# A change to a kernel

A Trainium2 kernel in raw Bass. Each change is traced through the code before it is run; then its result is given, and at the end why.

## The inputs

From the reference program:

~~~python
kernel_name = 'mk_flamingo_gated_d2_seqx_r8_758f5d'
~~~

The reference program's inputs, by name, type and shape:

~~~text
x: float32 [8, 128, 256]
ctx_2048: float32 [8, 128, 256]
g_xattn: float32 [2]
g_ffn: float32 [2]
L0_xattn_Wq: float32 [256, 256]
L0_xattn_Wk: float32 [256, 256]
L0_xattn_Wv: float32 [256, 256]
L0_ffn_gate_w: float32 [8, 256]
L0_ffn_W: float32 [256, 256]
L0_ffn_atoms: float32 [64, 2048]
L0_ffn_expert_atom_weights: float32 [8, 64]
L0_ffn_importance: float32 [8, 2048]
L0_ffn_mask_idx: int32 [2048]
L1_xattn_context_lens: int32 [1]
L1_xattn_Wq: float32 [256, 256]
L1_xattn_bq: float32 [256]
L1_xattn_gq: float32 [256]
L1_xattn_Wk: float32 [256, 256]
L1_xattn_bk: float32 [256]
L1_xattn_gk: float32 [256]
L1_xattn_Wv: float32 [256, 256]
L1_xattn_bv: float32 [256]
L1_xattn_Wk_img: float32 [256, 256]
L1_xattn_bk_img: float32 [256]
L1_xattn_gk_img: float32 [256]
L1_xattn_Wv_img: float32 [256, 256]
L1_xattn_bv_img: float32 [256]
L1_xattn_Wo: float32 [256, 256]
L1_xattn_bo: float32 [256]
L1_ffn_w_gate_up: float32 [2048, 256]
L1_ffn_w_down: float32 [256, 1024]
~~~

## The kernel

This version passes the check below. Parts that the changes do not touch are left out, as marked.

~~~python
from contextlib import ExitStack
import concourse.bass as bass
from concourse import mybir
F32 = mybir.dt.float32
F16 = mybir.dt.float16
BF16 = mybir.dt.bfloat16
I32 = mybir.dt.int32
U32 = mybir.dt.uint32
ALU = mybir.AluOpType
ACT = mybir.ActivationFunctionType
AX = mybir.AxisListType
P = 128
B, N, D = 8, 128, 256
KD = D // P
H0, DH0 = 32, 8
H1, DH1 = 16, 16
E, A, NS = 8, 64, 2048
NCH = NS // P
FF = 1024
LN_EPS, RMS_EPS, Q_EPS = 1e-5, 1e-6, 1e-5
ROUND = 1.5 * 2.0 ** 23
# ... lines 22 to 28 stand in the diff
a_s_pe a_exp a_pv_pe a_ot a_otok_pe a_rd a_att a_x
t_eq t_eqm t_cnt t_int t_new t_soft t_softact t_smt_pe t_smt t_dt_pe t_sig t_sigact t_wt
t_piece t_sum_pe t_vals t_zero t_zeroed t_stage t_scattered t_loaded b_table
# ... lines 32 to 38 stand in the diff
""".split()
class Tile:
    def __init__(self, pair, parity):
        self.pair, self.p = pair, parity
        self.b = pair * 2 + parity
        self.first = isinstance(pair, int) and self.b == 0
    def later(self, n):
        q = self.p + n
        return Tile(self.pair + q // 2, q % 2)
# ... lines 48 to 55 left out
def after(eng, sem, value):
    if not isinstance(value, int) or value > 0:
        eng.wait_ge(sem, value)
def wait_alone(eng, sem, value, s):
    eng.wait_ge(sem, value)
    eng.sem_inc(s["passed"], 1)
def strided(view, dims):
    return bass.AP(tensor=view.tensor, offset=view.offset, ap=[list(view.ap[0])] + [list(d) for d in dims])
def spread(dram, n):
    return bass.AP(tensor=dram.tensor, offset=dram.offset, ap=[[0, P], [1, n]])
def build(nc, x, ctx_t, g_xattn, g_ffn, a_wq, a_wkv, b_gate, b_w, b_atoms, b_eaw, b_imp, b_idx,
          c_wq, c_wkv, c_bqk, c_bv, c_gq, c_gk, c_wo, c_bo, d_wgu, d_wd, out):
    stack = ExitStack()
    with stack:
        def sb(name, shape, dt=F32):
            return stack.enter_context(nc.sbuf_tensor(name, shape, dt))
        s = {n: stack.enter_context(nc.semaphore(n)) for n in SEMAPHORES}
        pair = [stack.enter_context(nc.psum_tensor(f"banks{2 * i}_{2 * i + 1}", [P, 1024], F32)) for i in range(4)]
        bank = [pair[i // 2][:, (i % 2) * 512:(i % 2 + 1) * 512] for i in range(8)]
        def banks(first):
            return pair[first // 2][:, :]
        X = sb("X", [P, B, D])
        id32 = sb("id32", [P, P])
        id16 = sb("id16", [P, P], F16)
        idbf = sb("idbf", [P, P], BF16)
# ... lines 81 to 104 left out
        qs = [sb(f"qs{p}", [P, 8, P], F16) for p in range(2)]
        ks = [sb(f"ks{p}", [P, 8, P], F16) for p in range(2)]
        ve = [sb(f"ve{p}", [P, H0 * 32]) for p in range(2)]
        probs = [sb(f"probs{h}", [P, 16 * P]) for h in range(2)]
# ... lines 109 to 114 left out
        same_below = sb("same_below", [P, NS], BF16)
# ... lines 116 to 138 left out
        wb = sb("wb", [P, KD, D])
        gw = sb("gw", [P, KD, E])
        dw = sb("dw", [P, KD, E, D])
# ... lines 142 to 150 left out
        wqc = sb("wqc", [P, KD, D])
        wkvc = sb("wkvc", [P, KD, 2 * D])
        woc = sb("woc", [P, KD, D])
        bqk = sb("bqk", [P, 2 * D])
# ... lines 155 to 171 stand in the diff
        wgu = sb("wgu", [P, KD * 2 * FF])
        wd = sb("wd", [P, 8 * D])
        wgu_q = sb("wgu_q", [P, KD * 2 * FF], BF16)
        wd_q = sb("wd_q", [P, 8 * D], BF16)
# ... lines 176 to 189 left out
        xqt = [sb(f"xqt{p}", [P, KD, P], BF16) for p in range(2)]
# ... lines 191 to 198 left out
        def _(sp):
            sp.dma_start(X[:, 0:2, :], x[0:2].rearrange("b n d -> n b d")).then_inc(s["x_first"], 16)
            sp.dma_start(wqa[:, :, :], a_wq.rearrange("(k p) o -> p k o", p=P)).then_inc(s["wa_loaded"], 16)
# ... lines 202 to 206 left out
            sp.dma_start(wkva[:, :, :], a_wkv.rearrange("(k p) o -> p k o", p=P)).then_inc(s["wkv_loaded"], 16)
            load_ct(Tile(0, 1), 0)
            sp.dma_start(X[:, 2:B, :], x[2:B].rearrange("b n d -> n b d")).then_inc(s["x_rest"], 16)
# ... lines 210 to 213 left out
            sp.dma_start(wgu[:, :].rearrange("p (k o) -> p k o", k=KD), d_wgu.rearrange("(k p) o -> p k o", p=P)).then_inc(s["wgu_loaded"], 16)
# ... lines 215 to 220 left out
            sp.dma_start(woc[:, :, :], c_wo.rearrange("(k p) o -> p k o", p=P)).then_inc(s["wc_loaded"], 16)
            sp.dma_start(bqk[:, :], spread(c_bqk, 2 * D)).then_inc(s["cvec_loaded"], 16)
            sp.dma_start(bv[:, :], spread(c_bv, D)).then_inc(s["cvec_loaded"], 16)
# ... lines 224 to 230 left out
            sp.dma_start(table[:, :].rearrange("p (k n) -> p k n", k=KD),
                         scratch[0:D * D, :].rearrange("(k p n) e -> p k (n e)", p=P, k=KD)).then_inc(s["t_loaded"], 16)
# ... lines 233 to 235 left out
            with sp.Fori(0, B) as b:
                sp.wait_ge(s["d_out"], b + 1)
                sp.dma_start(out[b], X[:, b, :]).then_inc(s["stored"], 16)
            sp.wait_ge(s["stored"], 16 * B)
        @block.gpsimd
        def _(gp):
            gp.memset(id32[:, :], 0.0).then_inc(s["const_ready"], 1)
            gp.memset(ones[:, :], 1.0).then_inc(s["const_ready"], 1)
            gp.wait_ge(s["const_ready"], 2)
            gp.affine_select(out=id32[:, :], in_=id32[:, :], compare_op=ALU.not_equal, fill=1.0, base=0,
                             pattern=[[-1, P]], channel_multiplier=1).then_inc(s["const_ready"], 1)
            gp.memset(neghalf[:, :], -0.5)
            gp.memset(eps[:, 0:1], LN_EPS)
            gp.memset(eps[:, 1:2], D * RMS_EPS).then_inc(s["const_ready"], 1)
            gp.wait_ge(s["const_ready"], 4)
            gp.tensor_copy(id16[:, :], id32[:, :]).then_inc(s["const_ready"], 1)
            gp.tensor_copy(idbf[:, :], id32[:, :]).then_inc(s["const_ready"], 1)
            def ln_rstd(stage, t):
                T = stage * B + t.b
                gp.wait_ge(s["ln_mv"], T + 1)
                gp.tensor_tensor(veps[:, :], mv[:, 1:2], eps[:, 0:1], ALU.add).then_inc(s["ln_veps"], 1)
                gp.wait_ge(s["ln_veps"], T + 1)
                gp.tensor_tensor(rstd[:, :], veps[:, :], neghalf[:, 0:1], ALU.pow).then_inc(s["ln_rstd"], 1)
            def low_parts(t, hi, norm, done, width):
                reps = D // width
                q3 = qkn[:, 0:D].rearrange("p (h d) -> p h d", d=width).unsqueeze(2).broadcast_to([P, reps, 2, width])
                k3 = qkn[:, D:2 * D].rearrange("p (h d) -> p h d", d=width).unsqueeze(2).broadcast_to([P, reps, 2, width])
# ... lines 263 to 265 left out
                gp.tensor_tensor(q4[:, :, 2:4, :], q3, q4[:, :, 0:2, :], ALU.subtract).then_inc(s[done], 1)
                gp.wait_ge(s[hi], 2 * t.b + 2)
                gp.tensor_tensor(k4[:, :, 1:4:2, :], k3, k4[:, :, 0:3:2, :], ALU.subtract).then_inc(s[done], 1)
            def scatter(j):
# ... lines 270 to 273 left out
                gp.indirect_dma_start(out=scratch, out_offset=bass.IndirectOffsetOnAxis(ap=stage_idx[:, 0:1], axis=0),
                                      in_=stage_val[:, :], in_offset=None, compute_op=ALU.add)\
# ... lines 276 to 278 left out
            gp.iota(iota8[:, :], pattern=[[1, 8]], base=0, channel_multiplier=0, allow_small_or_imprecise_dtypes=True)
            gp.iota(dump[:, :], pattern=[[0, NCH]], base=D * D, channel_multiplier=1, allow_small_or_imprecise_dtypes=True)
            gp.memset(below[:, :], 0.0).then_inc(s["const_ready"], 1)
            gp.wait_ge(s["const_ready"], 7)
            gp.affine_select(out=below[:, :], in_=below[:, :], compare_op=ALU.is_gt, fill=1.0, base=1,
                             pattern=[[1, P]], channel_multiplier=-1).then_inc(s["const_ready"], 1)
            gp.memset(table[:, :], 0.0).then_inc(s["t_zero"], 1)
# ... lines 286 to 291 stand in the diff
                    ln_rstd(0, t.later(2))
                    if not t.first:
                        scatter(chunk)
                if ahead >= 1:
# ... lines 296 to 300 left out
                    scatter(0)
                elif ahead >= 2:
                    scatter(chunk + 1)
                    scatter(chunk + 2)
# ... lines 305 to 310 stand in the diff
            over_batches(gp, batch_b)
            def rms_c(t):
                gp.wait_ge(s["c_sq"], 2 * t.b + 2)
                gp.tensor_tensor(ssce[:, :], ssc[:, :], eps[:, 1:2].broadcast_to([P, 2]), ALU.add).then_inc(s["c_sse"], 1)
# ... lines 315 to 319 left out
            low_parts(Tile(0, 0), "c_hi", "c_norm", "c_lo", DH1)
            rms_c(Tile(0, 1))
            def batch_c(t, ahead):
                if ahead >= 1:
                    low_parts(t.later(1), "c_hi", "c_norm", "c_lo", DH1)
# ... lines 325 to 331 left out
            def batch_d(t, ahead):
# ... lines 333 to 335 left out
                gp.tensor_scalar(hr, hid, hm[:, 2:3], ROUND, ALU.mult, ALU.add).then_inc(s["d_hround"], 1)
            over_batches(gp, batch_d)
        @block.scalar
        def _(act):
# ... lines 340 to 342 left out
            act.dma_start(idx_col[:, :], b_idx.rearrange("(c p) -> p c", p=P), allow_slow_non_contiguous=True).then_inc(s["idx_loaded"], 16)
            act.dma_start(idx_row, spread(b_idx, NS)).then_inc(s["idx_loaded"], 16)
            act.dma_start(gains[:, 0:2], spread(g_xattn, 2)).then_inc(s["small_loaded"], 16)
            act.dma_start(gains[:, 2:4], spread(g_ffn, 2)).then_inc(s["small_loaded"], 16)
# ... lines 347 to 350 left out
            def square_a(t):
# ... lines 352 to 355 left out
                act.activation(qk_raw, QKA[:, :], ACT.Copy).then_inc(s["a_raw"], 1)
            def copy_v_a(t):
                act.wait_ge(s["kv_pe"], t.b + 1)
                after(act, s["a_pv_pe"], 2 * t.b - 2)
                for R, nr in ((0, 3), (1, 3), (2, 2)):
                    src = strided(XVA[:, 96 * R:], [[32, nr], [8, 4], [1, 8]])
                    dst = strided(ve[t.p][:, 384 * R:], [[137, nr], [32, 4], [1, 8]])
# ... lines 363 to 373 left out
            def copy_qs(t, ready, src, done):
                act.wait_ge(s[ready], t.b + 1)
                act.activation(qs[t.p][:, :, :].rearrange("p w n -> p (w n)"), src, ACT.Copy).then_inc(s[done], 1)
            def exp_a(t, step):
                half, pair = step // 2, step % 2
                act.wait_ge(s["a_s_pe"], 4 * t.b + step + 1)
                act.activation(probs[half][:, pair * 1024:(pair + 1) * 1024], banks(2 * pair), ACT.Exp,
                               scale=float(DH0) ** 0.5 * ROOT_UNIT ** 2).then_inc(s["a_exp"], 1)
            def copy_ot(t):
                act.wait_ge(s["a_pv_pe"], 2 * t.b + 2)
                after(act, s["a_otok_pe"], t.b)
                act.activation(ots[:, :], OTA[:, 0:384], ACT.Copy).then_inc(s["a_ot"], 1)
            t0, t1 = Tile(0, 0), Tile(0, 1)
# ... lines 387 to 390 left out
            act.activation(sig[:, :], imp[:, :], ACT.Exp, scale=-1.0).then_inc(s["t_sigact"], 1)
            square_a(t0)
            act.wait_ge(s["ve_ready"], 3)
# ... lines 394 to 396 left out
            act.wait_ge(s["small_loaded"], 32)
# ... lines 398 to 401 left out
            def gate_exp(t):
                act.wait_ge(s["b_gate"], GATE * t.b + 3)
                act.activation(gsm[:, 1:2], gsm[:, 0:1], ACT.Exp).then_inc(s["b_exp"], 1)
# ... lines 405 to 433 left out
            def below_mask(t):
                act.wait_ge(s["w_tern"], 2 * t.b + 1)
                for i, (w, n) in enumerate(((wgu, 512), (wd, 256))):
                    at = slice(512 * i, 512 * i + n)
                    act.activation(sgn[:, at], w[:, bass.ds(t.b * n, n)], ACT.Sign, bias=wlim[:, i, 0:1]).then_inc(s["w_sign"], 1)
                    act.wait_ge(s["w_sign"], 2 * t.b + i + 1)
                    act.activation(neg[:, at], sgn[:, at], ACT.Relu, scale=-1.0).then_inc(s["w_mask"], 1)
            act.wait_ge(s["w_scale"], 5)
            below_mask(t0)
            def square_c(t):
                act.wait_ge(s["c_qkb"], t.b + 1)
                after(act, s["c_sq"], 2 * t.b)
                for i in range(2):
                    act.activation(junk[:, i * D:(i + 1) * D], qkn_raw[:, i * D:(i + 1) * D], ACT.Square,
                                   accum_out=ssc[:, i:i + 1]).then_inc(s["c_sq"], 1)
            qkn_raw = sq
            def batch_b(t, ahead):
# ... lines 451 to 453 left out
                    below_mask(t.later(1))
                else:
                    copy_xt(2, t0, bank[7][:, 0:256])
# ... lines 457 to 478 stand in the diff
            def batch_c(t, ahead):
                exp_c(t, 0)
                if ahead >= 1:
                    high_parts(t.later(1), ("c_norm", 2 * t.later(1).b + 2), DH1, "c_stk_pe", "c_hi")
# ... lines 483 to 494 stand in the diff
                    copy_ont(t.later(-1))
            over_batches(act, batch_c)
            def copy_xqt(t):
                act.wait_ge(s["d_xqt_pe"], t.b + 1)
                act.activation(xqt[t.p][:, :, :].rearrange("p k n -> p (k n)"), bank[4][:, :].bitcast(BF16)[:, 0:256],
                               ACT.Copy).then_inc(s["d_xqt"], 1)
            def tanh_d(t, h):
# ... lines 502 to 504 left out
                act.activation(th[:, h * 512:(h + 1) * 512], bank[2 * h][:, :], ACT.Tanh, scale=alpha[t.p][:, 1:2])\
                   .then_inc(s["d_th"], 1)
            def ints_d(t):
                act.wait_ge(s["d_hround"], t.b + 1)
                after(act, s["d_hqt_pe"], t.b)
                act.activation(hq[:, :], hr, ACT.Copy, bias=-ROUND).then_inc(s["d_hq"], 1)
            def copy_hqt(t):
                act.wait_ge(s["d_hqt_pe"], t.b + 1)
                after(act, s["d_down_pe"], t.b)
                act.activation(hqt[:, :, :].rearrange("p k n -> p (k n)"), bank[5][:, :].bitcast(BF16), ACT.Copy)\
# ... lines 515 to 519 left out
            copy_xqt(t1)
# ... lines 521 to 532 left out
        def _(pe):
            mm, tr = nc.tensor.matmul, nc.tensor.transpose
            t0, t1 = Tile(0, 0), Tile(0, 1)
# ... lines 536 to 566 left out
            def scores_a(t, step):
# ... lines 568 to 572 left out
                for g in range(4):
                    for j in range(2):
                        h4 = 2 * pair + j
                        rows = slice(32 * h4, 32 * h4 + 32)
# ... lines 577 to 600 left out
            pe.wait_ge(s["const_ready"], 3)
            xn_a(t0)
            pe.wait_ge(s["wa_loaded"], 16)
            pe.wait_ge(s["wkv_loaded"], 16)
            qkv_a(t0)
            pe.wait_ge(s["t_soft"], 3)
            tr(OTA[0:A, 256:256 + E], eaw_soft[:, :], id32[0:E, 0:E]).then_inc(s["t_smt_pe"], 1)
# ... lines 608 to 613 left out
            pe.wait_ge(s["const_ready"], 6)
# ... lines 615 to 673 left out
            mm(bank[5][:, 0:2], ones[:, :], wsum[:, :], start=True, stop=True).then_inc(s["w_sum_pe"], 1)
            pe.wait_ge(s["b_table"], 2 * KD)
# ... lines 676 to 682 left out
            def v_c(t):
                pe.wait_ge(s[f"ct_loaded{t.p}"], 16 * (B // 2) + t.pair * 16 + 16)
                after(pe, s["c_ot"], t.b - 1)
                project(bank[6][:, 0:D], ct[t.p], lambda k: wkvc[:, k, D:2 * D]).then_inc(s["kv_pe"], 1)
            def q_c(t):
                pe.wait_ge(s["ln_xt"], 2 * B + t.b + 1)
                project(bank[7][:, 0:D], xt[t.p], lambda k: wqc[:, k, :]).then_inc(s["c_qk_pe"], 1)
            def batch_b(t, ahead):
# ... lines 691 to 704 left out
                    logits(t.later(1))
                else:
                    q_c(t0)
                experts(t, 3)
# ... lines 709 to 757 stand in the diff
                pe.wait_ge(s["c_on"], t.b + 1)
                for k in range(KD):
                    last = tr(bank[7][:, k * P:(k + 1) * P], on[:, k * P:(k + 1) * P], id32[:, :])
                last.then_inc(s["c_ont_pe"], 1)
            def out_c(t):
                pe.wait_ge(s["c_ont"], t.b + 1)
                project(bank[7][:, 0:D], ont, lambda k: woc[:, k, :]).then_inc(s["c_wo_pe"], 1)
            stack_q_c(t0)
            pe.wait_ge(s["w_scale"], 3)
            stack_k_c(t0)
            k_c(t1)
            xn_c(t1)
            q_c(t1)
# ... lines 771 to 782 stand in the diff
                    xn_c(t.later(2))
# ... lines 784 to 805 stand in the diff
            def turn_xq(t):
                pe.wait_ge(s["d_xq"], t.b + 1)
                after(pe, s["d_xqt"], t.b)
                for k in range(KD):
                    last = tr(bank[4][:, :].bitcast(BF16)[:, k * P:(k + 1) * P], xq[:, k * P:(k + 1) * P], idbf[:, :])
                last.then_inc(s["d_xqt_pe"], 1)
            def up(t):
                pe.wait_ge(s["d_xqt"], t.b + 1)
                for h in range(2):
                    after(pe, s["d_h"], 2 * t.b + h - 1)
                    for part in range(2):
                        for k in range(KD):
                            at = k * 2 * FF + part * FF + h * 512
                            last = mm(bank[2 * h + part][:, :], xqt[t.p][:, k, :], wgu_q[:, at:at + 512],
                                      start=(k == 0), stop=(k == KD - 1))
                    last.then_inc(s["d_up_pe"], 1)
            def turn_hq(t):
                pe.wait_ge(s["d_hq"], t.b + 1)
                after(pe, s["d_hqt"], t.b)
                for k in range(8):
                    last = tr(bank[5][:, :].bitcast(BF16)[:, k * P:(k + 1) * P], hq[:, k * P:(k + 1) * P], idbf[:, :])
                last.then_inc(s["d_hqt_pe"], 1)
            def down(t):
                pe.wait_ge(s["d_hqt"], t.b + 1)
                after(pe, s["d_out"], t.b)
                for k in range(8):
# ... lines 832 to 838 stand in the diff
            t7 = Tile(3, 1)
            turn_out_c(t7)
            turn_on(t7)
# ... lines 842 to 851 left out
        def _(v):
            t0, t1 = Tile(0, 0), Tile(0, 1)
            def row(t):
                return X[:, bass.ds(t.b, 1), :].rearrange("p a d -> p (a d)")
# ... lines 856 to 860 left out
            def normalise(stage, t):
# ... lines 862 to 865 left out
                v.tensor_scalar(xn[:, :], row(t), mv[:, 0:1], rstd[:, 0:1], ALU.subtract, ALU.mult)\
                 .then_inc(s["ln_xn"], 1)
            def layer_norm(stage, t):
                measure(stage, t)
                normalise(stage, t)
            def by_head(view, h, d):
                return view.rearrange("p (h d) -> p h d", d=d)
            def sums_a(t):
                v.wait_ge(s["a_sq"], t.b + 1)
                v.tensor_reduce(ss[:, :], by_head(sq[:, :], 2 * H0, DH0), AX.X, ALU.add).then_inc(s["a_ss"], 1)
            def root_a(t):
                R = ROOT * t.b
# ... lines 878 to 880 left out
                v.tensor_scalar(a, ss[:, :], float(DH0) * RMS_EPS, None, ALU.add).then_inc(s["a_rs"], 1)
                v.wait_ge(s["a_rs"], R + 1)
                v.tensor_scalar(y.bitcast(I32), a.bitcast(I32), -0.5, float(0x5F3759DF), ALU.mult, ALU.add).then_inc(s["a_rs"], 1)
                for i in range(2):
# ... lines 885 to 889 left out
                    v.scalar_tensor_tensor(h, other, -10.0 / 3.0, other, ALU.add, ALU.mult).then_inc(s["a_rs"], 1)
                    v.wait_ge(s["a_rs"], R + 4 * i + 5)
                    v.scalar_tensor_tensor(h if i else other, h, 5.0, y, ALU.add, ALU.mult).then_inc(s["a_rs"], 1)
                    y, other = other, y
            def norm_a(t):
# ... lines 895 to 897 left out
                v.tensor_tensor(by_head(qkn[:, :], 2 * H0, DH0), by_head(qk_raw, 2 * H0, DH0),
                                rs[:, :].unsqueeze(2).broadcast_to([P, 2 * H0, DH0]), ALU.mult).then_inc(s["a_qkn"], 1)
            def copy_ks(t, ready, src, done):
                v.wait_ge(s[ready], t.b + 1)
                v.tensor_copy(ks[t.p][:, :, :].rearrange("p w n -> p (w n)"), src).then_inc(s[done], 1)
            def output_a(t):
# ... lines 904 to 906 left out
                v.reciprocal(strided(rd[:, 24:], [[1, 4], [4, 2]]),
                             strided(OTA[:, 264:], [[32, 4], [9, 2]])).then_inc(s["a_rd"], 1)
# ... lines 909 to 915 left out
                v.scalar_tensor_tensor(row(t), att[:, :], tg[:, 0:1], row(t), ALU.mult, ALU.add).then_inc(s["a_x"], 1)
            v.memset(ve[0][:, :], 0.0).then_inc(s["ve_ready"], 1)
            v.memset(ve[1][:, :], 0.0).then_inc(s["ve_ready"], 1)
            v.wait_ge(s["ve_ready"], 2)
# ... lines 920 to 922 left out
            last.then_inc(s["ve_ready"], 1)
            def softmax_of_atoms():
                v.wait_ge(s["atoms_loaded"], 48)
                v.tensor_reduce(eaw_max[:, :], eaw[:, :], AX.X, ALU.max, negate=True).then_inc(s["t_soft"], 1)
                v.wait_ge(s["t_softact"], 1)
                v.reciprocal(eaw_max[:, :], eaw_sum[:, :]).then_inc(s["t_soft"], 1)
# ... lines 929 to 932 left out
            def sigmoid():
                v.wait_ge(s["t_sigact"], 1)
                v.tensor_scalar(rest[:, :], sig[:, :], 1.0, None, ALU.add).then_inc(s["t_sig"], 1)
                v.wait_ge(s["t_sig"], 1)
                v.reciprocal(imp[:, :], rest[:, :]).then_inc(s["t_sig"], 1)
            def compare_positions():
                v.wait_ge(s["idx_loaded"], 32)
                v.tensor_tensor(same[:, :].rearrange("p (c n) -> p c n", c=NCH), idx_row.rearrange("p (c n) -> p c n", c=NCH),
                                idx_col[:, :].unsqueeze(2).broadcast_to([P, NCH, P]), ALU.is_equal).then_inc(s["t_eq"], 1)
# ... lines 942 to 947 left out
                v.scalar_tensor_tensor(rowid[:, :], cf[:, :], float(D), rf[:, :], ALU.mult, ALU.add).then_inc(s["t_new"], 1)
            def weighted_values():
# ... lines 950 to 955 left out
                v.tensor_tensor(rest[:, :], wt[:, :], piece[0][:, :], ALU.subtract).then_inc(s["t_piece"], 1)
# ... lines 957 to 962 left out
            def number_rows():
# ... lines 964 to 976 left out
                v.tensor_tensor(cf[:, :], rf[:, :], rowid[:, :], ALU.add).then_inc(s["t_new"], 1)
                v.wait_ge(s["t_new"], 7)
                v.tensor_copy(newid[:, :], cf[:, :]).then_inc(s["t_new"], 2)
            def merge_table(k, half):
# ... lines 981 to 985 left out
                v.tensor_tensor(dw[:, k, of, :], by_e[:, of, :], wb[:, k, :].unsqueeze(1).broadcast_to([P, E // 2, D]),
                                ALU.add).then_inc(s["b_table"], 1)
            def choose(t):
# ... lines 989 to 994 left out
                v.tensor_tensor(gsm[:, 0:1], m8[:, 1:2], m8[:, 0:1], ALU.subtract).then_inc(s["b_gate"], 1)
                v.max_index(i8[:, :], m8[:, :], l8[:, :]).then_inc(s["b_gate"], 1)
            def gates(t):
                G = GATE * t.b
                v.wait_ge(s["b_exp"], t.b + 1)
                v.tensor_scalar(gsm[:, 2:3], gsm[:, 1:2], 1.0, None, ALU.add).then_inc(s["b_gate"], 1)
# ... lines 1001 to 1003 left out
                v.reciprocal(gsm[:, 3:4], gsm[:, 2:3]).then_inc(s["b_gate"], 1)
# ... lines 1005 to 1007 left out
                v.scalar_tensor_tensor(oh[:, 0, :], iota8[:, :], i2[:, 0:1], oh[:, 1, :], ALU.is_equal, ALU.add).then_inc(s["b_gate"], 1)
# ... lines 1009 to 1011 left out
            v.wait_ge(s["x_first"], 16)
# ... lines 1013 to 1023 left out
            v.wait_ge(s["x_rest"], 16)
            v.wait_ge(s["tanh_done"], 1)
            def batch_a(t, ahead):
# ... lines 1027 to 1047 left out
                if ahead == 0:
# ... lines 1049 to 1056 left out
                    v.tensor_reduce(wsum[:, :], wabs[:, :, :], AX.X, ALU.add).then_inc(s["w_sum"], 2)
            over_batches(v, batch_a)
            output_a(Tile(3, 1))
            def ternary(t):
                for i, (w, wq, n) in enumerate(((wgu, wgu_q, 512), (wd, wd_q, 256))):
                    v.wait_ge(s["w_mask"], 2 * t.b + i + 1)
                    v.scalar_tensor_tensor(wq[:, bass.ds(t.b * n, n)], w[:, bass.ds(t.b * n, n)], wlim[:, i, 0:1],
                                           neg[:, 512 * i:512 * i + n], ALU.is_gt, ALU.subtract).then_inc(s["w_tern"], 1)
            def combine(t, unit):
# ... lines 1066 to 1068 left out
                for j in range(2):
                    e = 2 * unit + j
                    v.wait_ge(s["b_y"], 8 * t.b + e + 8)
                    v.scalar_tensor_tensor(row(t), bank[unit][:, j * D:(j + 1) * D], gate[t.p][:, e:e + 1], row(t),
                                           ALU.mult, ALU.add).then_inc(s["b_y"], 1)
# ... lines 1074 to 1086 left out
            v.wait_ge(s["c_vec"], 1)
            v.tensor_reduce(gscale[:, 0:1], gqk[:, 0, :], AX.X, ALU.max, apply_absolute_value=True).then_inc(s["c_vec"], 1)
            v.wait_ge(s["c_vec"], 2)
            v.tensor_scalar(gscale[:, 0:1], gscale[:, 0:1], 1e-30, None, ALU.max).then_inc(s["c_vec"], 1)
# ... lines 1091 to 1105 stand in the diff
            def norm_c(t):
                v.wait_ge(s["c_rs"], t.b + 1)
                after(v, s["c_lo"], 2 * t.b)
                v.scalar_tensor_tensor(qkn[:, 0:D], sq[:, 0:D], rsc[:, 0:1], gqk[:, 1, :], ALU.mult, ALU.mult)\
                 .then_inc(s["c_norm"], 1)
                v.tensor_scalar(qkn[:, D:2 * D], sq[:, D:2 * D], rsc[:, 1:2], float(D) ** 0.5, ALU.mult, ALU.mult).then_inc(s["c_norm"], 1)
            def batch_b(t, ahead):
# ... lines 1113 to 1115 left out
                    measure(2, t0)
                combine(t, 0)
                if ahead == 0:
                    normalise(2, t0)
# ... lines 1120 to 1126 stand in the diff
                    choose(t.later(1))
                else:
                    bias_qk(t0)
                if ahead >= 2:
# ... lines 1131 to 1133 left out
                    norm_c(t0)
                if ahead >= 1:
                    gates(t.later(1))
            over_batches(v, batch_b)
# ... lines 1138 to 1162 stand in the diff
                v.wait_ge(s["c_wo"], t.b + 1)
                v.scalar_tensor_tensor(row(t), wo_out[:, :], tg[:, 1:2], row(t), ALU.mult, ALU.add).then_inc(s["c_x"], 1)
            def quantise(t):
                v.wait_ge(s["ln_xn"], 3 * B + t.b + 1)
                v.tensor_reduce(am[:, :], xn[:, :], AX.X, ALU.max, apply_absolute_value=True).then_inc(s["d_amax"], 1)
# ... lines 1168 to 1170 left out
                v.reciprocal(xsc[:, 0:1], ac[:, :]).then_inc(s["d_scale"], 1)
# ... lines 1172 to 1178 left out
                v.tensor_scalar(xr[:, :], xn[:, :], xsc[:, 1:2], ROUND, ALU.mult, ALU.add).then_inc(s["d_round"], 1)
                v.wait_ge(s["d_round"], t.b + 1)
                after(v, s["d_xqt_pe"], t.b)
                v.tensor_scalar(xq[:, :], xr[:, :], -ROUND, None, ALU.add).then_inc(s["d_xq"], 1)
            def copy_ks_c(t):
                copy_ks(t, "c_stk_pe", bank[5][:, :].bitcast(F16), "c_ks")
            v.wait_ge(s["b_y"], 8 + 8 * B)
            layer_norm(2, t1)
            copy_ks_c(t0)
            bias_qk(t1)
# ... lines 1189 to 1210 stand in the diff
                if ahead >= 2:
# ... lines 1212 to 1228 stand in the diff
            quantise(t1)
            def swiglu(t, h):
                cols = slice(512 * h, 512 * h + 512)
                v.wait_ge(s["d_th"], 2 * t.b + h + 1)
                v.scalar_tensor_tensor(u[:, cols], th[:, cols], 1.0, bank[2 * h + 1][:, :], ALU.add, ALU.mult).then_inc(s["d_u"], 1)
# ... lines 1234 to 1236 left out
                v.scalar_tensor_tensor(hid[:, cols], bank[2 * h][:, :], alpha[t.p][:, 2:3], u[:, cols], ALU.mult, ALU.mult)\
                 .then_inc(s["d_h"], 1)
            def hidden_scale(t):
                v.wait_ge(s["d_h"], 2 * t.b + 2)
                v.tensor_reduce(hm[:, 0:1], hid, AX.X, ALU.max, apply_absolute_value=True).then_inc(s["d_hmax"], 1)
# ... lines 1242 to 1244 left out
                v.reciprocal(hm[:, 0:1], hm[:, 1:2]).then_inc(s["d_hscale"], 1)
# ... lines 1246 to 1249 left out
            def output_d(t):
                v.wait_ge(s["d_beta"], t.b + 1)
                v.wait_ge(s["d_down_pe"], t.b + 1)
                v.scalar_tensor_tensor(row(t), bank[6][:, 0:D], alpha[t.p][:, 3:4], row(t), ALU.mult, ALU.add).then_inc(s["d_out"], 1)
# ... lines 1254 to 1312 left out
~~~

## The check

Each version is built for the chip and then run in the instruction-level simulator with its race detector on. The run must end, and the outputs must be finite and agree with the reference within bounds. A version can fail by a data race, a semaphore race, a deadlock, NaN or inf, wrong values, a read of memory that it has not written, or a refusal by the build. The simulator fills memory that was never written with NaN and refuses most reads of bytes that still belong to an earlier tile.

## Change 1, to the kernel above

~~~diff
--- before.py
+++ after.py
@@ -22,7 +22,7 @@
 ROOT_UNIT = 9 / 64
 ROOT, GATE = 10, 10
 SEMAPHORES = """
-passed const_ready ve_ready x_first x_rest ct_loaded0 ct_loaded1 wa_loaded wkv_loaded small_loaded idx_loaded
+passed c_pick const_ready ve_ready x_first x_rest ct_loaded0 ct_loaded1 wa_loaded wkv_loaded small_loaded idx_loaded
 atoms_loaded wb_loaded wc_loaded cvec_loaded wgu_loaded wd_loaded tanh_done
 ln_stats ln_mv ln_veps ln_rstd ln_xn ln_xt_pe ln_xt
 a_qk_pe kv_pe a_sq a_raw a_ss a_rs a_qkn a_v a_hi a_lo a_stq_pe a_stk_pe a_qs a_ks
@@ -32,7 +32,7 @@
 w_abs w_sum w_sum_pe w_scale w_sign w_mask w_tern
 b_log_pe b_gate b_exp b_y_pe b_y
 c_vec c_qkb c_vb c_qk_pe c_sq c_sse c_rs c_norm c_hi c_lo c_stq_pe c_stk_pe c_qs c_ks
-c_s_pe c_max c_nb c_exp c_pt_pe c_pt c_pv_pe c_ot c_otok_pe c_rd c_on c_ont_pe c_ont c_wo_pe c_wo
+c_s_pe c_max c_neg c_neg_t_pe c_neg_t c_shifted_pe c_exp c_pv_pe c_ot c_otok_pe c_rd c_on c_ont_pe c_ont c_wo_pe c_wo
 c_x
 d_amax d_scale d_round d_xq d_xqt_pe d_xqt d_up_pe d_th d_u d_h d_hmax d_hscale d_hround d_hq
 d_hqt_pe d_hqt d_down_pe d_beta d_out stored
@@ -155,17 +155,17 @@
         bv = sb("bv", [P, D])
         bo = sb("bo", [P, D])
         gqk = sb("gqk", [P, 2, D])
-        gscale = sb("gscale", [P, 4])
+        gscale = sb("gscale", [P, 3])
         ssc = sb("ssc", [P, 2])
         ssce = sb("ssce", [P, 2])
         rsc = sb("rsc", [P, 2])
         vce = [sb(f"vce{p}", [P, H1 * 32]) for p in range(2)]
         mx = sb("mx", [P, H1])
-        nb = sb("nb", [P, H1])
-        den = [sb(f"den{p}", [P, H1]) for p in range(2)]
-        pc, pts = probs
-        otc = sb("otc", [P, D])
-        rdc = [sb(f"rdc{p}", [P, H1]) for p in range(2)]
+        mneg = sb("mneg", [P, 2 * H1], BF16)
+        mneg_t = sb("mneg_t", [2 * H1, P], BF16)
+        pick = same_below[0:2 * H1, :]
+        otc = sb("otc", [P, 4 * P])
+        rdc = sb("rdc", [P, H1])
         on = sb("on", [P, D])
         ont = sb("ont", [P, KD, P])
         wo_out = sb("wo_out", [P, D])
@@ -286,6 +286,9 @@
             low_parts(Tile(0, 0), "a_hi", "a_qkn", "a_lo", DH0)
             gp.memset(vce[0][:, :], 0.0)
             gp.memset(vce[1][:, :], 0.0).then_inc(s["const_ready"], 1)
+            gp.wait_ge(s["const_ready"], 9)
+            for p in range(2):
+                gp.memset(strided(vce[p][:, 16:], [[32, H1], [1, 1]]), 1.0).then_inc(s["const_ready"], 1)
             def batch_a(t, ahead):
                 chunk = 3 * t.b - 2
                 if ahead >= 2:
@@ -305,6 +308,11 @@
             over_batches(gp, batch_a)
             ln_rstd(1, Tile(0, 0))
             ln_rstd(1, Tile(0, 1))
+            gp.memset(pick, 0.0).then_inc(s["c_pick"], 1)
+            for i in range(2):
+                gp.wait_ge(s["c_pick"], i + 1)
+                gp.affine_select(out=pick, in_=pick, compare_op=ALU.not_equal, fill=1.0, base=-H1 * i,
+                                 pattern=[[-1, H1], [0, P]], channel_multiplier=1).then_inc(s["c_pick"], 1)
             def batch_b(t, ahead):
                 if ahead >= 2:
                     ln_rstd(1, t.later(2))
@@ -457,22 +465,19 @@
                     square_c(t0)
                     high_parts(t0, ("c_norm", 2), DH1, "c_stk_pe", "c_hi")
             over_batches(act, batch_b)
-            def exp_c(t, k):
-                act.wait_ge(s["c_nb"], 2 * t.b + k // 2 + 1)
-                after(act, s["c_pt_pe"], 4 * t.b - 3 + k)
-                for i in range(4):
-                    at = 4 * k + i
-                    act.activation(pc[:, at * P:(at + 1) * P], bank[k][:, i * P:(i + 1) * P],
-                                   ACT.Exp, bias=nb[:, at:at + 1], scale=gscale[:, 2:3],
-                                   accum_out=den[t.p][:, at:at + 1]).then_inc(s["c_exp"], 1)
+            def exp_c(t, step):
+                act.wait_ge(s["c_shifted_pe"], 2 * t.b + step + 1)
+                after(act, s["c_pv_pe"], 2 * t.b - 2)
+                act.activation(probs[t.p][:, step * 1024:(step + 1) * 1024], banks(2), ACT.Exp, scale=gscale[:, 2:3])\
+                   .then_inc(s["c_exp"], 1)
             def copy_ont(t):
                 act.wait_ge(s["c_ont_pe"], t.b + 1)
                 act.activation(ont[:, :, :].rearrange("p k n -> p (k n)"), bank[7][:, 0:256], ACT.Copy)\
                    .then_inc(s["c_ont"], 1)
             def copy_otc(t):
-                act.wait_ge(s["c_pv_pe"], 4 * t.b + 4)
+                act.wait_ge(s["c_pv_pe"], 2 * t.b + 2)
                 after(act, s["c_otok_pe"], t.b)
-                act.activation(otc[:, :], bank[6][:, 0:256], ACT.Copy).then_inc(s["c_ot"], 1)
+                act.activation(otc[:, :], bank[6][:, :], ACT.Copy).then_inc(s["c_ot"], 1)
             copy_qs(t0, "c_stq_pe", bank[4][:, :].bitcast(F16), "c_qs")
             copy_xt(2, t1, bank[7][:, 0:256])
             square_c(t1)
@@ -483,12 +488,10 @@
                 if not t.first:
                     copy_otc(t.later(-1))
                 exp_c(t, 1)
-                exp_c(t, 2)
                 if ahead >= 2:
                     copy_xt(2, t.later(2), bank[7][:, 0:256])
                 if ahead >= 1:
                     copy_qs(t.later(1), "c_stq_pe", bank[4][:, :].bitcast(F16), "c_qs")
-                exp_c(t, 3)
                 if ahead >= 2:
                     square_c(t.later(2))
                 if not t.first:
@@ -709,49 +712,58 @@
             over_batches(pe, batch_b)
             def stack_q_c(t):
                 pe.wait_ge(s["c_lo"], 2 * t.b + 1)
-                after(pe, s["c_pt"], 4 * t.b - 3)
+                after(pe, s["c_max"], 2 * t.b)
                 turn_stack(stq, bank[4], "c_stq_pe")
             def stack_k_c(t):
                 pe.wait_ge(s["c_lo"], 2 * t.b + 2)
-                after(pe, s["c_pt"], 4 * t.b - 2)
+                after(pe, s["c_max"], 2 * t.b)
                 turn_stack(stk, bank[5], "c_stk_pe")
             def scores_c(t, step):
                 if step == 0:
                     pe.wait_ge(s["c_qs"], t.b + 1)
                     pe.wait_ge(s["c_ks"], t.b + 1)
-                after(pe, s["c_exp"], 16 * t.b - 8 + 8 * step)
+                    after(pe, s["c_neg_t"], t.b)
                 for w4 in range(4):
                     for j in range(2):
                         rows = slice(64 * j, 64 * j + 64)
                         w = 4 * step + w4
-                        last = mm(bank[2 * step + j][:, w4 * P:(w4 + 1) * P], qs[t.p][rows, w, :], ks[t.p][rows, w, :],
+                        last = mm(bank[4 * step + j][:, w4 * P:(w4 + 1) * P], qs[t.p][rows, w, :], ks[t.p][rows, w, :],
                                   start=True, stop=True)
                 last.then_inc(s["c_s_pe"], 1)
-            def turn_probs(t, k):
-                pe.wait_ge(s["c_exp"], 16 * t.b + 4 * k + 4)
-                after(pe, s["c_pt"], 4 * t.b + k - 1)
-                if k >= 2:
-                    pe.wait_ge(s["c_qs" if k == 2 else "c_ks"], min(t.b + 2, B) if isinstance(t.b, int) else t.b + 2)
-                for i in range(4):
-                    at = 4 * k + i
-                    last = tr(bank[4 + k % 2][:, i * P:(i + 1) * P], pc[:, at * P:(at + 1) * P], id32[:, :])
-                last.then_inc(s["c_pt_pe"], 1)
-            def pv_c(t, k):
-                step, j = k // 2, k % 2
-                pe.wait_ge(s["c_pt"], 4 * t.b + k + 1)
-                if k == 0:
+            def turn_maxima(t):
+                pe.wait_ge(s["c_neg"], 2 * t.b + 2)
+                tr(bank[0][:, :].bitcast(BF16)[0:2 * H1, 0:P], mneg[:, :], idbf[:, :]).then_inc(s["c_neg_t_pe"], 1)
+            def shifted_c(t, step):
+                pe.wait_ge(s["c_neg_t"], t.b + 1)
+                after(pe, s["c_exp"], 2 * t.b + step)
+                for w4 in range(4):
+                    for j in range(2):
+                        rows = slice(64 * j, 64 * j + 64)
+                        w = 4 * step + w4
+                        h = 2 * w + j
+                        dst = bank[2 + j][:, w4 * P:(w4 + 1) * P]
+                        mm(dst, ks[t.p][rows, w, :], qs[t.p][rows, w, :], start=True, stop=False)
+                        last = mm(dst, pick[:, h * P:(h + 1) * P], mneg_t[:, :], start=False, stop=True)
+                last.then_inc(s["c_shifted_pe"], 1)
+            def pv_c(t, step):
+                pe.wait_ge(s["c_exp"], 2 * t.b + step + 1)
+                if step == 0:
                     pe.wait_ge(s["c_vb"], min(t.b + 2, B) if isinstance(t.b, int) else t.b + 2)
                     after(pe, s["c_ot"], t.b)
                 for w4 in range(4):
-                    h = 2 * (4 * step + w4) + j
-                    last = mm(bank[6][32 * w4:32 * w4 + 32, step * P:(step + 1) * P], vce[t.p][:, 32 * h:32 * h + 32],
-                              pts[:, (4 * k + w4) * P:(4 * k + w4 + 1) * P], start=(j == 0), stop=(j == 1))
+                    for j in range(2):
+                        i = 2 * w4 + j
+                        h = 8 * step + i
+                        last = mm(bank[6][32 * (i % 4):32 * (i % 4) + 32, (2 * step + i // 4) * P:(2 * step + i // 4 + 1) * P],
+                                  vce[t.p][:, 32 * h:32 * h + 32],
+                                  probs[t.p][:, step * 1024 + j * 512 + w4 * P:step * 1024 + j * 512 + (w4 + 1) * P],
+                                  start=True, stop=True)
                 last.then_inc(s["c_pv_pe"], 1)
             def turn_out_c(t):
                 pe.wait_ge(s["c_ot"], t.b + 1)
                 after(pe, s["c_wo"], t.b)
                 pe.wait_ge(s["c_qkb"], min(t.b + 4, B) if isinstance(t.b, int) else t.b + 4)
-                for k in range(KD):
+                for k in range(4):
                     last = tr(bank[7][:, k * P:(k + 1) * P], otc[:, k * P:(k + 1) * P], id32[:, :])
                 last.then_inc(s["c_otok_pe"], 1)
             def turn_on(t):
@@ -771,12 +783,14 @@
             pe.wait_ge(s["b_y"], 8 * B + 8)
             scores_c(t0, 0)
             scores_c(t0, 1)
+            turn_maxima(t0)
+            pe.wait_ge(s["c_pick"], 3)
             def batch_c(t, ahead):
                 prev, nxt = t.later(-1), t.later(1)
-                turn_probs(t, 0)
+                shifted_c(t, 0)
                 if ahead >= 2:
                     k_c(t.later(2))
-                turn_probs(t, 1)
+                shifted_c(t, 1)
                 if ahead >= 1:
                     stack_q_c(nxt)
                 if ahead >= 2:
@@ -784,22 +798,19 @@
                 if ahead >= 1:
                     stack_k_c(nxt)
                     v_c(nxt)
+                if ahead >= 2:
+                    q_c(t.later(2))
                 pv_c(t, 0)
-                if ahead >= 2:
-                    q_c(t.later(2))
-                pv_c(t, 1)
                 if ahead >= 1:
                     scores_c(nxt, 0)
+                    scores_c(nxt, 1)
                 if not t.first:
                     turn_out_c(prev)
-                turn_probs(t, 2)
+                pv_c(t, 1)
                 if not t.first:
                     turn_on(prev)
-                pv_c(t, 2)
-                turn_probs(t, 3)
-                pv_c(t, 3)
-                if ahead >= 1:
-                    scores_c(nxt, 1)
+                if ahead >= 1:
+                    turn_maxima(nxt)
                 if not t.first:
                     out_c(prev)
             over_batches(pe, batch_c)
@@ -832,7 +843,7 @@
                     last = mm(bank[6][:, 0:D], hqt[:, k, :], wd_q[:, k * D:(k + 1) * D], start=(k == 0), stop=(k == 7))
                 last.then_inc(s["d_down_pe"], 1)
             pe.wait_ge(s["w_tern"], 2 * B + 1)
-            pe.wait_ge(s["c_pt"], 4 * B)
+            pe.wait_ge(s["c_max"], 2 * B)
             turn_xq(t0)
             up(t0)
             turn_xq(t1)
@@ -1091,15 +1102,13 @@
             v.wait_ge(s["c_vec"], 3)
             v.reciprocal(gscale[:, 1:2], gscale[:, 0:1]).then_inc(s["c_vec"], 1)
             v.tensor_scalar(gscale[:, 2:3], gscale[:, 0:1], float(DH1) ** -0.5, None, ALU.mult)
-            v.tensor_scalar(gscale[:, 3:4], gscale[:, 0:1], -float(DH1) ** -0.5, None, ALU.mult)
             v.wait_ge(s["c_vec"], 4)
             v.tensor_scalar(gqk[:, 1, :], gqk[:, 0, :], gscale[:, 1:2], float(D) ** 0.5, ALU.mult, ALU.mult).then_inc(s["c_vec"], 1)
             v.wait_ge(s["c_vec"], 5)
             def bias_v(t):
                 v.wait_ge(s["kv_pe"], B + t.b + 1)
-                v.tensor_tensor(strided(vce[t.p][:, 0:], [[64, 8], [48, 2], [1, 16]]),
-                                strided(bank[6][:, 0:], [[32, 8], [16, 2], [1, 16]]),
-                                strided(bv[:, 0:], [[32, 8], [16, 2], [1, 16]]), ALU.add).then_inc(s["c_vb"], 1)
+                v.tensor_tensor(strided(vce[t.p][:, 0:], [[32, H1], [1, DH1]]), by_head(bank[6][:, 0:D], H1, DH1),
+                                by_head(bv[:, :], H1, DH1), ALU.add).then_inc(s["c_vb"], 1)
             def bias_qk(t):
                 v.wait_ge(s["c_qk_pe"], t.b + 1)
                 v.tensor_tensor(sq[:, :], bank[7][:, :], bqk[:, :], ALU.add).then_inc(s["c_qkb"], 1)
@@ -1120,7 +1129,7 @@
                 combine(t, 1)
                 ternary(t)
                 if ahead == 0:
-                    v.wait_ge(s["const_ready"], 9)
+                    v.wait_ge(s["const_ready"], 11)
                     bias_v(t0)
                 combine(t, 2)
                 if ahead >= 1:
@@ -1138,25 +1147,28 @@
             def maxima(t, step):
                 cols = slice(8 * step, 8 * step + 8)
                 v.wait_ge(s["c_s_pe"], 2 * t.b + step + 1)
-                v.tensor_reduce(mx[:, cols], banks(2 * step).rearrange("p (h m) -> p h m", m=P), AX.X, ALU.max)\
+                if step == 0:
+                    after(v, s["c_neg"], 2 * t.b)
+                v.tensor_reduce(mx[:, cols].rearrange("p (w j) -> p j w", j=2),
+                                banks(4 * step).rearrange("p (j w m) -> p j w m", j=2, m=P), AX.X, ALU.max)\
                  .then_inc(s["c_max"], 1)
-                v.wait_ge(s["c_max"], 2 * t.b + step + 1)
-                after(v, s["c_exp"], 16 * t.b - 8 + 8 * step)
-                v.tensor_scalar(nb[:, cols], mx[:, cols], gscale[:, 3:4], None, ALU.mult).then_inc(s["c_nb"], 1)
-            def copy_pt(t, k):
-                v.wait_ge(s["c_pt_pe"], 4 * t.b + k + 1)
-                if k == 0:
-                    after(v, s["c_pv_pe"], 4 * t.b)
-                v.tensor_copy(pts[:, k * 512:(k + 1) * 512], bank[4 + k % 2][:, :]).then_inc(s["c_pt"], 1)
+            def negate_maxima(t):
+                v.wait_ge(s["c_max"], 2 * t.b + 2)
+                after(v, s["c_neg_t_pe"], t.b)
+                v.tensor_scalar(mneg[:, 0:H1], mx[:, :], -1.0, None, ALU.mult).then_inc(s["c_neg"], 1)
+                v.wait_ge(s["c_neg"], 2 * t.b + 1)
+                v.scalar_tensor_tensor(mneg[:, H1:2 * H1], mx[:, :], -1.0, mneg[:, 0:H1], ALU.mult, ALU.subtract)\
+                 .then_inc(s["c_neg"], 1)
+            def copy_maxima(t):
+                v.wait_ge(s["c_neg_t_pe"], t.b + 1)
+                v.tensor_copy(mneg_t[:, :], bank[0][:, :].bitcast(BF16)[0:2 * H1, 0:P]).then_inc(s["c_neg_t"], 1)
             def output_c(t):
                 v.wait_ge(s["c_otok_pe"], t.b + 1)
+                after(v, s["c_on"], t.b)
+                v.reciprocal(rdc[:, :].unsqueeze(2), strided(bank[7][:, DH1:], [[32, H1], [1, 1]])).then_inc(s["c_rd"], 1)
                 v.wait_ge(s["c_rd"], t.b + 1)
-                v.tensor_tensor(by_head(on[:, :], H1, DH1), by_head(bank[7][:, 0:D], H1, DH1),
-                                rdc[t.p][:, :].unsqueeze(2).broadcast_to([P, H1, DH1]), ALU.mult).then_inc(s["c_on"], 1)
-            def inverse_den(t):
-                v.wait_ge(s["c_exp"], 16 * t.b + 16)
-                v.reciprocal(strided(rdc[t.p][:, 0:], [[8, 2], [1, 2], [2, 4]]), den[t.p][:, :].rearrange("p (s j w) -> p s j w", s=2, j=2))\
-                 .then_inc(s["c_rd"], 1)
+                v.tensor_tensor(by_head(on[:, :], H1, DH1), strided(bank[7][:, 0:], [[32, H1], [1, DH1]]),
+                                rdc[:, :].unsqueeze(2).broadcast_to([P, H1, DH1]), ALU.mult).then_inc(s["c_on"], 1)
             def residual_c(t):
                 v.wait_ge(s["c_wo_pe"], t.b + 1)
                 v.tensor_tensor(wo_out[:, :], bank[7][:, 0:D], bo[:, :], ALU.add).then_inc(s["c_wo"], 1)
@@ -1189,22 +1201,22 @@
             norm_c(t1)
             maxima(t0, 0)
             maxima(t0, 1)
+            negate_maxima(t0)
+            copy_maxima(t0)
             def batch_c(t, ahead):
                 prev, nxt = t.later(-1), t.later(1)
                 if ahead >= 2:
                     measure(2, t.later(2))
                 if not isinstance(t.b, int) or t.b >= 2:
                     residual_c(t.later(-2))
-                copy_pt(t, 0)
                 if ahead >= 2:
                     normalise(2, t.later(2))
                 if ahead == 0:
                     v.wait_ge(s["c_x"], B - 2)
                     v.wait_ge(s["ln_xt_pe"], 3 * B)
                     layer_norm(3, t0)
-                copy_pt(t, 1)
-                if ahead == 0:
                     quantise(t0)
+                    layer_norm(3, t1)
                 if ahead >= 1:
                     copy_ks_c(nxt)
                     bias_v(nxt)
@@ -1212,17 +1224,14 @@
                     bias_qk(t.later(2))
                 if ahead >= 1:
                     maxima(nxt, 0)
+                    maxima(nxt, 1)
+                    negate_maxima(nxt)
                 if not t.first:
                     output_c(prev)
-                copy_pt(t, 2)
                 if ahead >= 2:
                     norm_c(t.later(2))
-                if ahead == 0:
-                    layer_norm(3, t1)
-                copy_pt(t, 3)
-                inverse_den(t)
-                if ahead >= 1:
-                    maxima(nxt, 1)
+                if ahead >= 1:
+                    copy_maxima(nxt)
             over_batches(v, batch_c)
             t7 = Tile(3, 1)
             residual_c(t7.later(-1))
~~~

### Trace

1. Hunks in order.
- Semaphores: `c_pick`, `c_neg`, `c_neg_t_pe`, `c_neg_t`, `c_shifted_pe` arrive; `c_nb`, `c_pt_pe`, `c_pt` go.
- Buffers: `mneg`, `mneg_t`, `pick` (a view of `same_below`); `otc` doubles to 512 columns; `rdc` becomes single; `nb`, `den`, `pts` go.
- GpSimd: ones into `vce` column 16 of each head; builds `pick`.
- ScalarE: `exp_c` has two steps over banks 2 and 3; `copy_otc` reads all of bank 6.
- TensorE: scores go to banks 0,1 and 4,5; `turn_maxima`, `shifted_c`, a new `pv_c`, four output transposes, new order.
- Stage D waits on `c_max`.
- VectorE: `gscale` column 3 goes; `bias_v`, `maxima`, `output_c` change; `negate_maxima` and `copy_maxima` arrive; `layer_norm(3, t1)` moves up.

2. Is `const_ready` still exact? Printed increments are 1 to 3 (memsets, select), 4 (eps), 5 and 6 (copies), 7 and 8 (`below`), 9 (`vce[1]`). The new code waits for 9, then raises 10 and 11. VectorE waits for 11 before `bias_v(t0)`. That orders zeros, ones and bias writes.

3. `pick`: memset gives 1, each select waits for the previous count, and the end is 3, awaited by `pe.wait_ge(s["c_pick"], 3)`. The affine value is p - 16i - h, so rows h and 16+h become 1 in block h. The pattern counts 16*128 = 2048 elements, the width of the view. Old readers of `same_below` are in left-out lines. The memset follows all batch_a scatters, which need the row numbers, and `ln_rstd(1, ...)`, but the closing line is unseen.

4. Maxima layout. `banks(4 * step)` is pair 0, then pair 2. The input is (j, w, m); `mx` is viewed as (w j) -> j w, so head 8*step + 2*w + j receives its own maximum. `scores_c` uses w = 4*step+w4 and rows 64j, the same head. For t=0, bf16(-mx) goes to `mneg[:, 0:16]`; after `c_neg` 1, (-mx) - high goes to the rest. `turn_maxima` waits for 2. Its output is [32,128] bf16, contiguous and of even length, the form the Trainium skill's PSUM page allows for a transpose.

5. Are the values right? `ks` stationary with `qs` moving gives [key, query]. The high/low row products are symmetric, so the swap gives the transposed score. The second matmul adds `mneg_t[h, n] + mneg_t[16+h, n]`, the negated maximum of query n, in two bf16 parts. It follows the `start=True` matmul to the same columns at once, so the written bits are set; the next w4's start clears them only after this pair has finished. `scale=gscale[:, 2:3]` is positive, because the value was clamped to 1e-30 and multiplied by a positive constant.

6. Row tiles. For j=1 the first matmul into bank 3 uses partitions 64 to 127 and the second uses 0 to 31. Do these collide? The Trainium skill's PSUM page warns that writes from different row tiles into one bank and quadrant can collide on hardware. TensorE issue order alone does not remove that warning. For j=0 the rows overlap. No printed line orders the j=1 pair beyond the queue. Whether the simulator's check models this is not shown. It stays open as the main risk.

7. Banks 2 and 3. `shifted_c(0,0)` follows the `b_y` wait for 8B+8, so stage B readers are finished. `shifted_c(0,1)` waits for `c_exp` 1; at t=3 the steps wait for 6 and 7. Exp waits for 2t+step+1. No overlap.

8. Banks 0, 4 and 5. `turn_maxima(t)` overwrites bank 0 after `c_neg` 2t+2, beyond both reductions. `scores_c(nxt,0)` waits for `c_neg_t` t+1, so the copy is complete. `stack_q_c(nxt)` and `stack_k_c(nxt)` wait for `c_max` 2t+2. Scores step 1 follows the `c_qs` and `c_ks` waits made in step 0, so the stacks have been read.

9. Buffers across tiles. `probs[t.p]` is rewritten after `c_pv_pe` 2t-2, exactly both reads of t-2. `mneg` waits for `c_neg_t_pe` t. `mneg_t` is rewritten after the transpose of nxt, behind `shifted_c(t,1)` in TensorE's program-order completion. `qs`, `ks` and `vce` of nxt are written after PE outputs that follow the last reads from t-1.

10. PV: `probs` block step*1024 + j*512 + w4*128 is head 8*step+2*w4+j, matching `vce` at 32h. Output goes to partitions 32*(h%4) and block h//4. Sixteen writes fill all [128,512] of bank 6, so `copy_otc` reads nothing unwritten. After four transposes head h lies at column 32h and its denominator at 32h+16, as `output_c` reads. Each PV matmul is complete by itself, so bit clearing does no harm.

11. Bank 6: `v_c(nxt)` waits for `c_ot` t, and `pv_c(t,0)` waits for `c_vb` t+2 and `c_ot` t. Bank 7: `turn_out_c(prev)` now covers columns 256 to 511. Its `c_qkb` wait is prev.b+4 = t+3, so the q and k of t+2 have been read. The later `k_c` comes after `turn_on(prev)`, which waits for `c_on`, closing the wider read.

12. Cycles, trip t=3. PE: shifted 0, k(5), shifted 1, stack q(4), xn(5), stack k(4), v(4), q(5), pv 0, scores(4), turn_out(2), pv 1, turn_on(2), turn_maxima(4), out(2). q(5) needs `copy_xt`, after `exp_c(3,1)`, already fed. VectorE does measure(5), residual(1), normalise(5), ks, bias_v, bias_qk, maxima, negate, output(2), norm(5), copy. ScalarE's `copy_otc(2)` needs `c_pv_pe` 6, earned last trip. Each wait points backward. First trip: before-loop `copy_maxima(t0)` feeds `c_neg_t` 1.

13. Last trip, t=7. VectorE waits for `c_x` 6, met by residuals 0 to 5, then runs `quantise(t0)` and `layer_norm(3, t1)`. The reads of `xn` precede its rewrite on VectorE. The matching GpSimd order is left out. Afterwards `up(t0)` overwrites banks 0 to 3: `shifted_c(7,0)` waited for `c_neg_t` 8 and `pv_c(7,1)` for `c_exp` 16. Bank 4 has the `c_max` 16 wait.

14. Operands: bf16 pairs with bf16 and f16 with f16. `mneg_t` is written to SBUF from one PSUM input, legal for VectorE. GpSimd touches SBUF only. Space grows by about 1 KiB, so no sum is made.

15. Weighing: counts, layouts and order agree on first, middle and last trips. Open are the j=1 row-tile change in bank 3 (possible B), the hidden readers of `same_below`, and the build's acceptance of a two-dimensional pattern on a flat view. The riskiest new access that closes is the widened bank 7 write, closed by the `c_qkb` wait and then `turn_on`'s `c_on` wait. The forecast is a pass.

Verdict before the run: it passes the check (chance of passing: 69 in 100).

### Result

The version passed the check.

## Why change 1 passed

A near version failed with a data race:

~~~text
PsumBankConflict: PSUM bank conflict (core 0): Activation READ(banks2_3) and the earlier PE WRITE(banks2_3) both use PSUM bank 2, partitions 0-31, and nothing orders them: the earlier instruction is PE instruction #968 and engine Activation is only synchronized with PE instructions through #953.
Prior Instruction I-2446 :  PE Matmult out=[dt.float32@banks2_3_set+384:[[1024, 128], [1, 128]]] in=[dt.float16@qs0_set+896:[[1024, 64], [1, 128]], dt.float16@ks0_set+896:[[1024, 64], [1, 128]]] start_tensor_calc=True stop_tensor_calc=False tile_size=(64, 128) tile_position=(0, 0) 
[cut]
~~~

From that version to this one:

~~~diff
--- before.py
+++ after.py
@@ -736,5 +736,5 @@
             def shifted_c(t, step):
                 pe.wait_ge(s["c_neg_t"], t.b + 1)
-                after(pe, s["c_exp"], 2 * t.b - 1 + step)
+                after(pe, s["c_exp"], 2 * t.b + step)
                 for w4 in range(4):
                     for j in range(2):
~~~

The tightest new reuse is banks 2 and 3. Both `shifted_c` steps of a tile write `bank[2 + j]`, and `exp_c` reads `banks(2)` between them. `after(pe, s["c_exp"], 2 * t.b + step)` keeps this right: exponentials raise `c_exp` twice per tile, so step 0 waits for all earlier tiles (2t) and step 1 also for this tile's first exponential (2t+1).

The near version had `2 * t.b - 1 + step`. Its step 1 waited only for 2t, which does not include `exp_c(t, 0)`; its step 0 waited for 2t-1, one less as well, but there `pv_c(t-1, 1)` had already waited for 2t. The message names a write to `banks2_3_set+384` from `qs0_set+896` and `ks0_set+896`. Offset 896 is w=7 and offset 384 is w4=3, so this is step 1, j=0, of an even tile. The Activation read was synchronized only through #953, before #968. It is likely `exp_c(t, 0)`, whose wait for `c_shifted_pe` covers step 0 only; the message does not name the tile.

The code supplies the missing order. The message states the rule: same bank and quadrant, two engines, nothing ordering them. The Trainium skill's PSUM page calls this a real collision on trn2.

The trace in hindsight. The forecast was right. Step 7 decided it: it counts `c_exp` 6 and 7 at t=3, which are 2t and 2t+1, and sets them against the exponentials' own waits. The result settles, for this checker, the build's acceptance of the two-dimensional `pick` pattern and the hidden `same_below` readers, doubts that steps 3 and 15 rested on left-out lines or on the builder. Step 13 also left a GpSimd order to unseen lines. Step 6's doubt, row tiles at partitions 64 to 127 and 0 to 31 both writing bank 3, is closed only for the simulator. On a chip it remains open: not run.

To carry over. When two steps per tile reuse the same PSUM banks, recount the writer's wait against the reader's increments for each step, together with the waits the writer has already passed: step s of tile t needs 2t+s finished reads, and here one less at step 1 lets TensorE write under ScalarE's read.
